# A change to a kernel

A Trainium2 kernel in raw Bass. Each change is traced through the code before it is run; then its result is given, and at the end why.

## The inputs

The reference program's inputs, by name, type and shape:

~~~text
x: float32 [6250, 64]
src: int32 [200000]
dst: int32 [200000]
edge_attr_16: float32 [200000, 16]
edge_attr_32: float32 [200000, 32]
L0_gnn_msg_w1: float32 [3, 144, 64]
L0_gnn_msg_b1: float32 [3, 64]
L0_gnn_msg_w2: float32 [3, 64, 64]
L0_gnn_msg_b2: float32 [3, 64]
L0_gnn_upd_w: float32 [3, 128, 64]
L0_gnn_upd_b: float32 [3, 64]
L1_gnn_W_f: float32 [160, 64]
L1_gnn_b_f: float32 [64]
L1_gnn_W_s: float32 [160, 64]
L1_gnn_b_s: float32 [64]
L1_gnn_gamma: float32 [64]
L1_gnn_beta: float32 [64]
L3_gnn_u: float32 [256, 64]
L3_gnn_W1: float32 [96, 128]
L3_gnn_b1: float32 [128]
L3_gnn_W2: float32 [192, 64]
L3_gnn_b2: float32 [64]
~~~

## The kernel

This version passes the check below. Parts that the changes do not touch are left out, as marked.

~~~python
from contextlib import ExitStack, contextmanager
import concourse.bass as bass
from concourse import mybir
F32 = mybir.dt.float32
I32 = mybir.dt.int32
BF16 = mybir.dt.bfloat16
FP16 = mybir.dt.float16
FP8 = mybir.dt.float8e4
ALU = mybir.AluOpType
ACT = mybir.ActivationFunctionType
AX = mybir.AxisListType.X
P = 128
N = 6250
E = 200000
D = 64
# ... lines 16 to 22 left out
GT = 4
# ... lines 24 to 28 left out
NRUN = NG * P
CF = E // P
TAIL = E - P * CF
OC = 8
NOCT = -(-(CF + 1) // OC)
C = NOCT * OC
LAST = CF - (NOCT - 1) * OC
assert 0 <= LAST < OC and TAIL > 0 and NOCT % 2 == 0
WB = 52
# ... lines 38 to 44 left out
WC = 7
# ... lines 46 to 50 left out
def build(nc, x, src, dst, ea16, ea32, w1, b1, w2, b2, wu, bu, wf, bf, ws, bs, gamma, beta, v1_in, c1, v2, c2, out):
    ctx = ExitStack()
    def sb(name, shape, dt=F32):
        return ctx.enter_context(nc.sbuf_tensor(name, shape, dt))
    stage_sems = [[]]
    def sem(name):
        stage_sems[-1].append(nc.alloc_semaphore(name))
        return stage_sems[-1][-1]
# ... lines 59 to 66 left out
    with ctx:
        by_src = dram("by_src", [NS, RW])
        by_dst = dram("by_dst", [2 * NRUN, RUN_W])
        spread_g = dram("spread_g", [NRUN, GT * 2 * D])
# ... lines 71 to 102 left out
        gate_bias = sb("gate_bias", [P, 2, D])
        gb = sb("gb", [P, 2, D])
        wgate = sb("wgate", [P, 4 * D])
        table_bias = sb("table_bias", [P, LAYERS, 2, D])
        wge_diag = sb("wge_diag", [P, 4 * 2 * D])
# ... lines 108 to 118 left out
        stage = sb("stage", [P, WC, P])
        stage_t = sb("stage_t", [P, WC, P])
        small = sb("small", [P, 4, NW])
        small_i = sb("small_i", [P, NW], I32)
        banks = [ctx.enter_context(nc.psum_tensor(f"bank{i}", [P, 512], F32)) for i in range(7)]
        bank_bf = ctx.enter_context(nc.psum_tensor("bank_bf", [P, 1024], BF16))
# ... lines 125 to 129 left out
        def then(dve, ins):
            vector_count[0] += 1
            ins.then_inc(vector_step, 1)
            dve.wait_ge(vector_step, vector_count[0])
        def rolling(eng, steps, width, last_lag, tick):
# ... lines 135 to 137 left out
                def part(lag):
                    s = i * width + (k - lag)
                    if isinstance(i, int) and not 0 <= s < steps:
                        return None
                    return (k - lag) % width, s, i * width + (k - lag + 1), i + ((k - lag) // width + 1)
# ... lines 143 to 150 left out
        def at_least(eng, s, value, scale=1):
            if isinstance(value, int) and value <= 0:
                return
            eng.wait_ge(s, value * scale)
# ... lines 155 to 164 left out
        b2left = kept.enter_context(nc.sbuf_tensor("b2left", [1, 2, LAYERS, 8 * D], F32))
# ... lines 166 to 168 left out
        def ob(name, shape, dt=F32):
            return order.enter_context(nc.sbuf_tensor(name, shape, dt))
# ... lines 171 to 189 left out
        before = ob("before", [P, 4, NW])
# ... lines 191 to 196 left out
        def window_hots(dve, to, first):
            cols = iota_b[:, 0:WB].rearrange("p (a q r) -> p a q r", a=1, r=4).broadcast_to([P, 2 * OC, WB // 4, 4])
# ... lines 199 to 212 left out
        hots_ready, hots_read, counted = sem("hots_ready"), sem("hots_read"), sem("counted")
# ... lines 214 to 220 left out
        with ExitStack() as stack:
# ... lines 222 to 256 left out
            def _(sp):
# ... lines 258 to 269 left out
                for l in range(LAYERS):
                    for e in range(2):
                        half = slice(e * D, (e + 1) * D)
# ... lines 273 to 303 left out
            def _(act):
                rows = NS // P
# ... lines 306 to 311 left out
            def _(dve):
# ... lines 313 to 365 left out
                for o in (1, 0):
# ... lines 367 to 371 left out
                    dve.tensor_scalar(base4[:, o, :], win4[:, o, :], float(P), None, ALU.mult).then_inc(win4_ready, 1)
# ... lines 373 to 376 left out
                then(dve, dve.tensor_tensor(starts[:, 1, :], flip_ps, starts[:, 0, :], ALU.subtract))
                for t in tables:
                    dve.tensor_copy(t[0:NW, 0, 1, :], starts[:, 1, :])
                then(dve, dve.tensor_copy(tables[0][0:NW, 0, 0, :], place[0][0:NW, :]))
                for t in tables:
                    dve.tensor_tensor(t[0:NW, 1, 1, :], starts[:, 1, :], t[0:NW, 0, 1, :], ALU.subtract)
                then(dve, dve.tensor_tensor(tables[0][0:NW, 1, 0, :], place[0][0:NW, :], tables[0][0:NW, 0, 0, :],
                                            ALU.subtract))
            @block.tensor
            def _(pe):
# ... lines 387 to 401 left out
                pe.sem_inc(counted, 1)
# ... lines 403 to 407 left out
                    pe.matmul(ends_ps[:, o * NW:(o + 1) * NW], lhsT=chunks_wide[:, o, :], rhs=upto[:], start=True, stop=True)
                pe.matmul(base_ps, lhsT=upper[0:NW, 0:NW], rhs=chunks[:], start=True, stop=True).then_inc(based, 1)
                pe.wait_ge(starts_ready, 1)
# ... lines 411 to 419 stand in the diff
                mats += [wtab[:, l, 0:D], wtab[:, l, D:], we[:, l, :], wm2[:, l, :], wupd[:, 0, l, :], wupd[:, 1, l, :]]
            for k, m in enumerate(mats):
                last = dve.tensor_reduce(wmean[0:m.shape[0], k:k + 1], m, AX, ALU.add)
            then(dve, dve.tensor_reduce(bmean[:], biases[:], AX, ALU.add))
            for k, m in enumerate(mats):
                r = m.shape[0]
                then(dve, dve.tensor_scalar(wmean[0:r, k:k + 1], wmean[0:r, k:k + 1], 1.0 / D, None, ALU.mult))
                last = dve.tensor_scalar(m, m, wmean[0:r, k:k + 1], None, ALU.subtract)
            then(dve, last)
            then(dve, dve.tensor_scalar(bmean[:], bmean[:], 1.0 / D, None, ALU.mult))
            dve.tensor_tensor(biases[:], biases[:], bmean[:].rearrange("p (k a) -> p k a", a=1).broadcast_to(
                [P, 3 * LAYERS, D]), ALU.subtract).then_inc(centred, 1)
# ... lines 432 to 434 left out
            for q in range(3):
# ... lines 436 to 439 left out
                then(dve, dve.tensor_copy(piece, left))
                rest = b2left[:, q, :, :].rearrange("p l (a f) -> p l a f", a=8)
                then(dve, dve.tensor_tensor(rest, left, piece, ALU.subtract))
                left = rest
# ... lines 444 to 456 left out
        def sorting(name, shape, dt=F32):
            return sort_stack.enter_context(nc.sbuf_tensor(name, shape, dt))
        def sort_edges():
            WS = 4
# ... lines 461 to 489 left out
            with nc.Block() as block:
                @block.sync
                def _(sp):
                    def load(h, i):
                        at_least(sp, copied[h], 3 * i)
                        cols = bass.ds((WS * i + h) * OC, OC)
                        sp.dma_start(st16[h][:], e16_c[:, cols, :]).then_inc(staged[h], 16)
# ... lines 497 to 503 left out
                    cols = slice((steps - 1) * OC, (steps - 1) * OC + LAST)
# ... lines 505 to 520 left out
                def _(act):
# ... lines 522 to 532 left out
                    def tick(part):
# ... lines 534 to 545 left out
                        if p := part(3):
# ... lines 547 to 549 left out
                            cols = bass.ds(st * OC, OC)
# ... lines 551 to 584 left out
                def _(dve):
                    def pick(h, n, u):
                        m = 2 * (n - 1) + u + 1
                        dve.wait_ge(s["looked"], m)
                        hot = hots[h][:].rearrange("p (c a o) w -> p c a o w", a=1, o=2)[:, 4 * u:4 * u + 4, :, 1, 0:NW]
# ... lines 590 to 657 left out
                def _(pe):
# ... lines 659 to 679 left out
                    def compare(h, u, t):
                        cols = hots_t[h][:, 4 * u * P:4 * (u + 1) * P]
# ... lines 682 to 731 left out
        def move_runs():
            MG = 4
            W = 4
            steps = NG // MG
            def mb(name, shape, dt=F32, slots=1):
                return [moving.enter_context(nc.sbuf_tensor(f"{name}{k}", shape, dt)) for k in range(slots)]
# ... lines 738 to 754 left out
            s = {n: sem(f"move_{n}") for n in ("ids", "past", "here", "noted", "targets", "aimed", "next", "own", "key",
                                               "hot", "blank", "turned", "hot_t", "e16", "e32", "e16_turned", "e32_turned", "e16_side", "e32_side", "at")}
# ... lines 757 to 816 left out
                                act.sem_inc(s["at"], 1)
# ... lines 818 to 839 left out
                                pe.sem_inc(s["at"], 1)
# ... lines 841 to 899 left out
                            dve.sem_inc(s["at"], 1)
# ... lines 901 to 926 left out
        S = NEAR[:, :, 0:D]
# ... lines 928 to 930 left out
        WA = 4
        WB8 = 8
# ... lines 933 to 940 left out
        state = NEAR[:].rearrange("p w f -> p (w f)")
        TILE = 2 * GT * D
        hot = [state[:, h * TILE:(h + 1) * TILE].bitcast(BF16).rearrange("p (t n) -> p t n", n=P) for h in range(WB8)]
        far_in = [state[:, (WB8 + h) * TILE:(WB8 + h + 1) * TILE].rearrange("p (t f) -> p t f", f=D) for h in range(WA)]
# ... lines 945 to 950 left out
            s = {n: sem(f"{n}_a{l}") for n in ("near", "expanded", "act_out", "dve_out")}
# ... lines 952 to 958 left out
                def tiles(name, shape, dt=F32):
                    return [stack.enter_context(nc.sbuf_tensor(f"{name}{h}_a{l}", shape, dt)) for h in range(WU)]
# ... lines 961 to 971 left out
                    def tick(part):
                        if p := part(0):
                            h, st, n, nth = p
                            at_least(sp, s["expanded"], 4 * (n - WU))
                            sp.dma_start(hot_of[h][:].bitcast(BF16).rearrange("p (g j) n -> p g (j n)", g=UG),
                                         hots[:, bass.ds(UG * st, UG), :]).then_inc(hot_in[h], 16)
                            sp.dma_start(e_of[h][:], e_rows[:, bass.ds(UG // 2 * st, UG // 2), :]).then_inc(hot_in[h], 16)
# ... lines 979 to 1006 left out
                    def tick(part):
                        if p := part(0):
                            h, st, n, nth = p
                            w = window_ids(mybir.EngineType.Pool, 1, UG * st, UG)
                            at_least(pool, s["expanded"], 4 * (n - WU))
                            for g in range(UG):
                                pool.tensor_copy(near_of[h][:, g, :, :], NEAR_FAR[:, bass.ds(w[g], 1), 1, :, :]
                                                 .rearrange("p a q f -> p (a q) f")).then_inc(s["near"], 1)
# ... lines 1015 to 1017 left out
                    def tick(part):
                        if p := part(1):
                            h, st, n, nth = p
                            at_least(act, written[h], 16 * (nth - 1))
                            for r in (0, 1):
                                act.wait_ge(s["expanded"], 4 * (n - 1) + r + 1)
                                act.activation(pair_rows(h, r), quad(h, r), ACT.Copy).then_inc(s["act_out"], 1)
                        if p := part(2):
                            h, st, n, nth = p
                            act.wait_ge(s["act_out"], 2 * n)
                            act.wait_ge(s["dve_out"], 2 * n)
                            act.dma_start(rows[:, bass.ds(UG * st, UG), :],
                                          rows_of[h][:].rearrange("p k (g f) -> p (k g) f", g=2)).then_inc(written[h], 16)
# ... lines 1031 to 1035 left out
                    def tick(part):
                        if p := part(1):
                            h, st, n, nth = p
                            at_least(dve, written[h], 16 * (nth - 1))
                            for r in (2, 3):
                                dve.wait_ge(s["expanded"], 4 * (n - 1) + r + 1)
                                dve.tensor_copy(pair_rows(h, r), quad(h, r)).then_inc(s["dve_out"], 1)
# ... lines 1043 to 1081 left out
            def ring(h, nth):
                return 2 * nth - (h < WA)
# ... lines 1084 to 1091 left out
            def top(x_):
                return x_[:].bitcast(BF16)[:, :, 1:2 * D:2]
# ... lines 1094 to 1152 left out
                        pool.tensor_copy(gather_ids[k][:], run_ids[:, bass.ds(2 * first_step, 2 * WA)]).then_inc(s["ids"], 1)
# ... lines 1154 to 1173 left out
                            pool.tensor_copy(hot_wide[h % WA], hot[h][:, SPLIT:, :]).then_inc(s["hot_wide"], 1)
# ... lines 1175 to 1262 left out
                            act.sem_inc(s["at"], 1)
# ... lines 1264 to 1329 left out
                            pe.sem_inc(s["at"], 1)
# ... lines 1331 to 1369 left out
        def node_sweep(l, far=None, loads=None):
# ... lines 1371 to 1379 left out
            with ExitStack() as stack:
                def tiles(name, shape, dt=F32, slots=2):
                    return [stack.enter_context(nc.sbuf_tensor(f"{name}{h}_n{l}", shape, dt)) for h in range(slots)]
# ... lines 1383 to 1424 left out
                def _(pe):
# ... lines 1426 to 1432 left out
                    def tables(to, weights, i):
                        at, nw = windows_of(i)
                        for k in range(0, nw, 2):
                            for e in range(min(2, nw - k)):
                                half = slice(e * D, (e + 1) * D)
# ... lines 1438 to 1440 left out
                    def tick(part):
                        if update and (i := part(LU)) is not None:
# ... lines 1443 to 1446 left out
                            for k in range(0, nw, 2):
                                for q, side in enumerate((h_t, acc_t)):
                                    for e in range(min(2, nw - k)):
                                        half = slice(e * D, (e + 1) * D)
# ... lines 1451 to 1473 left out
                def _(act):
                    def tick(part):
                        if update and (i := part(LU)) is not None:
                            at, nw = windows_of(i)
                            cols, deep = (nw + 1) // 2, min(nw, 2) * D
# ... lines 1479 to 1483 left out
                        if (i := part(LB)) is not None:
                            at, nw = windows_of(i)
                            cols, deep = (nw + 1) // 2, min(nw, 2) * D
# ... lines 1487 to 1635 left out
        def arrived(eng, dma_sems, h, nth, parts=1):
            eng.wait_ge(dma_sems[h], nth * 16 * parts)
        def spread_gate():
            steps = NG // UG
            s = {n: sem(f"gate_spread_{n}") for n in ("near", "expanded", "act_out", "dve_out", "at")}
            hot_in = [sem(f"gate_spread_hot_in{h}") for h in range(WU)]
            written = [sem(f"gate_spread_written{h}") for h in range(WU)]
            hots_t = dst_hots_t.rearrange("(p g) s -> p g s", p=P)
            rows = spread_g.rearrange("(p g) f -> p g f", p=P)
            quads = [banks[k][:] for k in range(7)] + [bank_bf[:].bitcast(F32)]
            with ExitStack() as stack:
                def tiles(name, shape, dt=F32):
                    return [stack.enter_context(nc.sbuf_tensor(f"gate_{name}{h}", shape, dt)) for h in range(WU)]
# ... lines 1649 to 1659 left out
                def _(sp):
                    def tick(part):
                        if p := part(0):
                            h, st, n, nth = p
                            at_least(sp, s["expanded"], UG * (n - WU))
                            sp.dma_start(hot_of[h][:].bitcast(BF16).rearrange("p (g j) n -> p g (j n)", g=UG),
                                         hots_t[:, bass.ds(UG * st, UG), :]).then_inc(hot_in[h], 16)
                    rolling(sp, steps, WU, 0, tick)
                @block.tensor
                def _(pe):
                    def tick(part):
                        if p := part(1):
                            h, st, n, nth = p
                            arrived(pe, hot_in, h, nth)
                            for g in range(UG):
                                pe.wait_ge(s["near"], UG * (n - 1) + g + 1)
                                at_least(pe, s["dve_out" if g % 2 else "act_out"], 2 * (n - 3) + g // 2 + 1)
                                pe.sem_inc(s["at"], 1)
# ... lines 1678 to 1686 left out
                def _(pool):
                    def tick(part):
                        if p := part(0):
                            h, st, n, nth = p
                            w = window_ids(mybir.EngineType.Pool, 0, UG * st, UG)
                            at_least(pool, s["expanded"], UG * (n - 2))
                            for g in range(UG):
                                pool.tensor_copy(near_of[h % 2][:, g, :, :], GATEB[:, bass.ds(w[g], 1), :, :]
                                                 .rearrange("p a q f -> p (a q) f")).then_inc(s["near"], 1)
                    rolling(pool, steps, WU, 0, tick)
                @block.scalar
                def _(act):
                    def tick(part):
                        if p := part(1):
                            h, st, n, nth = p
                            at_least(act, written[h], 16 * (nth - 1))
                            for g in range(0, UG, 2):
                                act.wait_ge(s["expanded"], UG * (n - 1) + g + 1)
                                act.activation(rows_of[h][:, g, :], quads[UG * (h % 2) + g], ACT.Copy).then_inc(s["act_out"], 1)
                        if p := part(2):
                            h, st, n, nth = p
                            act.wait_ge(s["act_out"], 2 * n)
                            act.wait_ge(s["dve_out"], 2 * n)
                            act.dma_start(rows[:, bass.ds(UG * st, UG), :], rows_of[h][:]).then_inc(written[h], 16)
                    rolling(act, steps, WU, 2, tick)
# ... lines 1712 to 1714 left out
                def _(dve):
                    def tick(part):
                        if p := part(1):
                            h, st, n, nth = p
                            at_least(dve, written[h], 16 * (nth - 1))
                            for g in range(1, UG, 2):
                                dve.wait_ge(s["expanded"], UG * (n - 1) + g + 1)
                                dve.tensor_copy(rows_of[h][:, g, :], quads[UG * (h % 2) + g]).then_inc(s["dve_out"], 1)
                    rolling(dve, steps, WU, 1, tick)
# ... lines 1724 to 1732 stand in the diff
            hots = src_hots.rearrange("(p g) s -> p g s", p=P)
# ... lines 1734 to 1741 stand in the diff
                hot = [state[:, h * TILE // 2:(h + 1) * TILE // 2].bitcast(FP8).rearrange("p (t n) -> p t n", n=P)
                       for h in range(WB8)]
                hot_t = tiles("hot_t", [P, 2 * GT, P], FP8, WA)
                OF = 2 * 3 * 2 * D // 2
# ... lines 1746 to 1760 stand in the diff
                def top(x_):
                    return x_[:].bitcast(BF16)[:, :, 1:2 * D:2]
                def half(x_, k):
                    return x_[:].rearrange("p g (j k f) -> p (g j) k f", k=2, f=D)[:, :, k, :]
                def ring(h, nth):
                    return 2 * nth - (h < WA)
                @block.sync
                def _(sp):
                    def tick(part):
                        if p := part(0):
                            h, st, n, nth = p
                            at_least(sp, s["near"], 2 * (n - WA))
                            sp.dma_start(by_group(hot_t[h % WA]), hots_t[:, bass.ds(2 * st, 2), :]).then_inc(near_in[h % WA], 16)
                            sp.dma_start(e_t[h % WA][:], e_rows[:, bass.ds(2 * st, 2), :]).then_inc(near_in[h % WA], 16)
                            w = window_ids(mybir.EngineType.SP, 1, 2 * st, 2)
                            for g in range(2):
# ... lines 1777 to 1840 stand in the diff
                            pe.wait_ge(near_in[h % WA], 32 * ring(h, nth))
                            pe.wait_ge(near_of_in[h % WA], 32 * ring(h, nth))
                            at_least(pe, s["z"], n - 2)
                            pair = BH[2 * (h % 2):2 * (h % 2) + 2]
                            W64 = 4 * D
                            for g in range(2):
                                for a in range(2):
                                    rows64 = slice(64 * a, 64 * (a + 1))
                                    pe.matmul(pair[a][:, W64 * g:W64 * (g + 1)], lhsT=e_t[h % WA][rows64, g, :],
                                              rhs=wge_diag[rows64, W64 * a:W64 * (a + 1)], start=g == 0, stop=False,
                                              skip_group_check=True)
                            for a in range(2):
                                for g in range(2):
                                    for t in range(2):
                                        at = W64 * g + 2 * D * t
                                        for q in range(3):
                                            last = pe.matmul(pair[a][:, at:at + 2 * D],
                                                             lhsT=hot_t[h % WA][:, g * GT + 2 * a + t, :],
# ... lines 1859 to 1865 stand in the diff
                    def add_row(n, h, w, g):
                        row = ACC[:, bass.ds(w[g], 1), :].rearrange("p a f -> p (a f)")
                        mark = s["acc_added" if g else "acc_first"]
                        at_least(dve, mark, n - 1)
                        if g:
                            dve.wait_ge(s["acc_first"], n)
                        else:
# ... lines 1873 to 1947 stand in the diff
        GATEB = gate.enter_context(nc.sbuf_tensor("GATEB", [P, NW, 3, 2 * D], BF16))
        with new_stage():
            node_sweep(LAYERS, GATEB, load_own_runs)
# ... lines 1951 to 1956 left out
        def settle(name, batch):
            s = {n: sem(f"{name}_{n}") for n in (
                "node_sums", "node_means", "mean_ps", "acc_centre", "valid", "acc_square", "part", "var_ps", "bn_root", "bn_rec",
                "scale", "with_h", "with_beta", "scaled", "x_next", "zeroed", "x_sum", "x_mean", "centre", "square", "size", "root",
                "rec", "h", "top", "rest", "middle", "last")}
            mean, size = small[:, 0, :], small[:, 1, :]
            mean_ps, var_ps, scale_ps = (banks[k][:, 0:D] for k in range(3))
# ... lines 1964 to 1972 left out
            with nc.Block() as block:
                if batch:
                    @block.tensor
                    def _(pe):
                        pe.wait_ge(s["node_means"], 1)
                        pe.matmul(mean_ps, lhsT=ones[:], rhs=bn[:, 0, :], start=True, stop=True).then_inc(s["mean_ps"], 1)
                        for i in range(NWC):
                            pe.wait_ge(s["part"], i + 1)
                            last = pe.matmul(var_ps, lhsT=ones[:], rhs=stage[:, i, 0:D], start=i == 0, stop=i == NWC - 1)
                        last.then_inc(s["var_ps"], 1)
                @block.vector
                def _(dve):
                    if batch:
                        dve.tensor_reduce(bn[:, 0, :], ACC[:].rearrange("p w f -> p f w"), AX, ALU.add).then_inc(s["node_sums"], 1)
                        dve.wait_ge(s["node_sums"], 1)
                        dve.tensor_scalar(bn[:, 0, :], bn[:, 0, :], 1.0 / N, None, ALU.mult).then_inc(s["node_means"], 1)
                        dve.wait_ge(s["mean_ps"], 1)
                        for i in range(NWC):
                            dve.tensor_tensor(ACC[:, rows_of(i), :], ACC[:, rows_of(i), :], over(mean_ps),
                                              ALU.subtract).then_inc(s["acc_centre"], 1)
                        dve.wait_ge(s["acc_centre"], NWC)
                        dve.tensor_scalar(ACC[:, NW - 1, :], ACC[:, NW - 1, :], valid[:, 0:1], None, ALU.mult).then_inc(s["valid"], 1)
# ... lines 1995 to 2001 left out
                        dve.tensor_tensor(scale_ps, bn[:, 1, :], gb[:, 0, :], ALU.mult).then_inc(s["scale"], 1)
                        dve.wait_ge(s["scale"], 1)
                        dve.wait_ge(s["valid"], 1)
                    def tick(part):
                        if (i := part(1)) is not None:
                            dve.wait_ge(s["square"], i + 1)
                            dve.tensor_reduce(size[:, rows_of(i)], S[:, rows_of(i), :], AX, ALU.add).then_inc(s["size"], 1)
                        if (i := part(0)) is not None:
                            if batch:
                                dve.tensor_tensor(ACC[:, rows_of(i), :], ACC[:, rows_of(i), :], over(scale_ps),
                                                  ALU.mult).then_inc(s["scaled"], 1)
# ... lines 2013 to 2016 left out
                        if (i := part(1)) is not None:
                            dve.wait_ge(s["root"], i + 1)
                            dve.reciprocal(size[:, rows_of(i)], size[:, rows_of(i)]).then_inc(s["rec"], 1)
                            dve.wait_ge(s["rec"], i + 1)
                            dve.wait_ge(s["centre"], i + 1)
                            dve.scalar_tensor_tensor(out=H[:, rows_of(i), :], in0=H[:, rows_of(i), :], scalar=0.0,
                                                     in1=by_window(size[:, rows_of(i)]), op0=ALU.max,
                                                     op1=ALU.mult).then_inc(s["h"], 1)
# ... lines 2025 to 2045 left out
                def _(act):
# ... lines 2047 to 2054 left out
                    def tick(part):
                        if (i := part(1)) is not None:
                            act.wait_ge(s["size"], i + 1)
                            act.activation(size[:, rows_of(i)], size[:, rows_of(i)], ACT.Sqrt, bias=eps[:],
                                           scale=1.0 / D).then_inc(s["root"], 1)
# ... lines 2060 to 2089 left out
        def ab(name, shape, dt=F32, slots=1):
            return [sums.enter_context(nc.sbuf_tensor(f"{name}{h}", shape, dt)) for h in range(slots)]
        def spread_pass(name):
            steps = NG // UG
            s = {n: sem(f"{name}_spread_{n}") for n in ("near", "expanded", "act_out", "dve_out", "at")}
            hot_in = [sem(f"{name}_hot_in{h}") for h in range(WU)]
# ... lines 2096 to 2098 left out
            rows = spread_f.rearrange("(p g) f -> p g f", p=P)
            HALF = UG * GT // 2
            with ExitStack() as stack:
                def tiles(tile, shape, dt=F32):
                    return [stack.enter_context(nc.sbuf_tensor(f"{name}_{tile}{h}", shape, dt)) for h in range(WU)]
# ... lines 2104 to 2109 left out
                    def tick(part):
                        if p := part(0):
                            h, st, n, nth = p
                            at_least(sp, s["expanded"], 2 * (n - WU))
                            sp.dma_start(hot_of[h][:].bitcast(BF16).rearrange("p (g j) n -> p g (j n)", g=UG),
                                         hots[:, bass.ds(UG * st, UG), :]).then_inc(hot_in[h], 16)
# ... lines 2116 to 2125 left out
                                pe.sem_inc(s["at"], 1)
# ... lines 2127 to 2135 left out
                    def tick(part):
                        if p := part(0):
                            h, st, n, nth = p
                            w = window_ids(mybir.EngineType.Pool, 1, UG * st, UG)
                            at_least(pool, s["expanded"], 2 * (n - WU))
                            for g in range(UG):
                                pool.tensor_copy(near_of[h][:, g, :, :], NEAR_FAR[:, bass.ds(w[g], 1), 0, :, :]
                                                 .rearrange("p a q f -> p (a q) f")).then_inc(s["near"], 1)
# ... lines 2144 to 2146 left out
                    def tick(part):
                        if p := part(1):
                            h, st, n, nth = p
                            at_least(act, written[h], 16 * (nth - 1))
                            act.wait_ge(s["expanded"], 2 * n - 1)
                            act.activation(rows_of[h][:, 0, :], halves[2 * h], ACT.Copy).then_inc(s["act_out"], 1)
                        if p := part(2):
                            h, st, n, nth = p
                            act.wait_ge(s["act_out"], n)
                            act.wait_ge(s["dve_out"], n)
                            act.dma_start(rows[:, bass.ds(UG * st, UG), :],
                                          rows_of[h][:].rearrange("p k (g f) -> p (k g) f", g=UG // 2)).then_inc(written[h], 16)
# ... lines 2159 to 2163 left out
                    def tick(part):
                        if p := part(1):
                            h, st, n, nth = p
                            at_least(dve, written[h], 16 * (nth - 1))
                            dve.wait_ge(s["expanded"], 2 * n)
                            dve.tensor_copy(rows_of[h][:, 1, :], halves[2 * h + 1]).then_inc(s["dve_out"], 1)
                    rolling(dve, steps, WU, 1, tick)
        def sum_pass(name, with_edges):
            steps = NG // UG
            s = {n: sem(f"{name}_{n}") for n in ("ids", "acc_ps", "whole", "rest", "second", "last", "ones_e", "rest_e", "last_e")}
            acc_added = [sem(f"{name}_acc_added{g}") for g in range(UG)]
            hot_in = [sem(f"{name}_dst_hot_in{h}") for h in range(WU)]
# ... lines 2176 to 2179 left out
            with ExitStack() as stack:
                def tiles(tile, shape, dt=F32, slots=WU):
                    return [stack.enter_context(nc.sbuf_tensor(f"{name}_{tile}{h}", shape, dt)) for h in range(slots)]
# ... lines 2183 to 2187 left out
                rest = [x_.rearrange("p (t f) -> p t f", f=D) for x_ in (banks[6][:], bank_bf[:].bitcast(F32))]
# ... lines 2189 to 2191 left out
                ids = tiles("ids", [P, 2 * UG], I32, 2)
# ... lines 2193 to 2197 left out
                def top(x_):
                    return x_[:].bitcast(BF16)[:, :, 1:2 * D:2]
# ... lines 2200 to 2213 left out
                        pool.tensor_copy(ids[k][:], run_ids[:, bass.ds(UG * first_step, 2 * UG)]).then_inc(s["ids"], 1)
# ... lines 2215 to 2338 left out
            def tiles(name, shape, dt=F32, slots=2):
                return [stack.enter_context(nc.sbuf_tensor(f"out_{name}{h}", shape, dt)) for h in range(slots)]
# ... lines 2341 to 2403 left out
                def tick(part):
                    if (i := part(0)) is not None:
                        at, nw = windows_of(i)
                        cols, deep = (nw + 1) // 2, min(nw, 2) * D
                        act.wait_ge(s["h_turned"], i + 1)
                        at_least(act, s["product"], i - 1)
                        act.activation(h_t[i % 2][0:deep, 0:cols, :].rearrange("p k n -> p (k n)"), h_ps[0:deep, 0:cols * P],
                                       ACT.Copy).then_inc(s["h_t"], 1)
                        act.wait_ge(s["low_turned"], i + 1)
                        low = min(nw, 4)
                        act.activation(sums_t[i % 2][:, 0:low, :].rearrange("p k n -> p (k n)"), low_ps[0:SW, 0:low * P],
                                       ACT.Copy).then_inc(s["low_t"], 1)
# ... lines 2416 to 2472 left out
~~~

## The check

Each version is built for the chip and then run in the instruction-level simulator with its race detector on. The run must end, and the outputs must be finite and agree with the reference within bounds. A version can fail by a data race, a semaphore race, a deadlock, NaN or inf, wrong values, a read of memory that it has not written, or a refusal by the build. The simulator fills memory that was never written with NaN and refuses most reads of bytes that still belong to an earlier tile.

## Change 1, to the kernel above

~~~diff
--- before.py
+++ after.py
@@ -411,9 +411,6 @@
                 pe.transpose(flip_ps, starts[:, 1, :], ident[0:NW, 0:NW]).then_inc(starts_flipped, 1)
         def centre_weights(dve):
             dve.wait_ge(weights_in, n_weights[0])
-            for part in (wgate[:, 0:D], wgate[:, 2 * D:3 * D], gate_bias[:, 0, :],
-                         wge_diag[:].rearrange("p (t k f) -> p t k f", t=4, k=2)[:, :, 0, :]):
-                then(dve, dve.tensor_scalar(part, part, -1.0, None, ALU.mult))
             dve.memset(table_bias[:], 0.0)
             mats = []
             for l in range(LAYERS):
@@ -1724,9 +1721,9 @@
         def gate_pass():
             steps = NG // 2
             s = {n: sem(f"gate_{n}") for n in (
-                "ids", "near", "z_low", "z", "abs", "exps", "log_f", "log_s", "soft_f", "soft_s", "sig", "m", "rest", "piece2", "piece2_v",
-                "acc_ps", "acc_first", "acc_added", "at")}
-            far_ready = [sem(f"gate_far_ready{h}") for h in range(WA)]
+                "ids", "near", "z_low", "z", "sig", "size", "exp", "log", "soft", "m", "rest", "piece2", "piece2_v",
+                "hot_wide", "acc_ps", "acc_first", "acc_added", "at")}
+            far_ready = [sem(f"gate_far_ready{h}") for h in range(WB8)]
             near_in = [sem(f"gate_near_in{h}") for h in range(WA)]
             near_of_in = [sem(f"gate_near_of_in{h}") for h in range(WA)]
             hot_in = [sem(f"gate_hot_in{h}") for h in range(WB8)]
@@ -1734,8 +1731,8 @@
             hots_t = src_hots_t.rearrange("(p g) s -> p g s", p=P)
             e_rows = src_e32_t.rearrange("(p g) s -> p g s", p=P)
             BH, BA = banks[0:4], banks[4:6]
-            log_f, log_s = (x_.rearrange("p (t f) -> p t f", f=D) for x_ in (banks[6][:], bank_bf[:].bitcast(F32)))
-            LOW = GT
+            soft = [x_.rearrange("p (t f) -> p t f", f=D) for x_ in (banks[6][:], bank_bf[:].bitcast(F32))]
+            NARROW, LOW = 6, 3
             with ExitStack() as stack:
                 def tiles(name, shape, dt=F32, slots=2):
                     return [stack.enter_context(nc.sbuf_tensor(f"gate_{name}{h}", shape, dt)) for h in range(slots)]
@@ -1746,15 +1743,17 @@
                 near_of = [state[:, WB8 * TILE // 2 + h * OF:WB8 * TILE // 2 + (h + 1) * OF].bitcast(BF16)
                            .rearrange("p (g q f) -> p g q f", g=2, q=3) for h in range(WA)]
                 e_t = tiles("e_t", [P, 2, P], F32, WA)
-                far_in = tiles("far_in", [P, 2, GT * 2 * D], F32, WA)
+                z = tiles("z", [P, 2, GT * 2 * D], F32, WB8)
                 ids = tiles("ids", [P, 2 * WA], I32)
-                z = tiles("z", [P, 2, GT * 2 * D])
-                soft = tiles("soft", [P, 2, GT * 2 * D])
-                soft_f = stage[:].rearrange("p j f -> p (j f)")[:, 0:TILE].rearrange("p (t f) -> p t f", f=D)
-                sig = stage_t[:].rearrange("p j f -> p (j f)")[:, 0:TILE].rearrange("p (t f) -> p t f", f=D)
+                WIDE = WB8 * TILE // 2 + WA * OF
+                WT = (2 * GT - NARROW) * P
+                hot_wide = [state[:, WIDE + h * WT:WIDE + (h + 1) * WT].rearrange("p (j n) -> p j n", n=P)
+                            for h in range(WA)]
+                exps = [x_[:].rearrange("p j f -> p (j f)")[:, 0:TILE].rearrange("p (t f) -> p t f", f=D)
+                        for x_ in (stage, stage_t)]
                 m = tiles("m", [P, 2 * GT, D], F32, WA)
-                rest = tiles("rest", [P, 2 * GT, D])
-                piece2 = tiles("piece2", [P, 2 * GT, D], BF16)
+                rest = tiles("rest", [P, NARROW, D])
+                piece2 = tiles("piece2", [P, NARROW, D], BF16)
                 block = stack.enter_context(nc.Block())
                 def by_group(x_):
                     return x_[:].bitcast(BF16).rearrange("p (g j) n -> p g (j n)", g=2)
@@ -1777,64 +1776,69 @@
                                 sp.dma_start(near_of[h % WA][:, g, :, :].rearrange("p q f -> p (q f)"),
                                              NEARB[:, bass.ds(w[g], 1), :, :].rearrange("p a q f -> p (a q f)")
                                              ).then_inc(near_of_in[h % WA], 16)
-                        if p := part(0):
+                        if p := part(4):
                             h, st, n, nth = p
                             at_least(sp, s["acc_ps"], n - WB8)
                             sp.dma_start(by_group(hot[h]), hots[:, bass.ds(2 * st, 2), :]).then_inc(hot_in[h], 16)
-                    rolling(sp, steps, WB8, 0, tick)
+                    rolling(sp, steps, WB8, 4, tick)
                 @block.gpsimd
                 def _(pool):
                     def take_ids(k, first_step):
                         pool.tensor_copy(ids[k][:], own_runs[:, bass.ds(2 * first_step, 2 * WA)]).then_inc(s["ids"], 1)
                     def gather(h, g):
                         pool.indirect_dma_start(
-                            out=far_in[h % WA][:, g, :], out_offset=None, in_=spread_g,
+                            out=z[h][:, g, :], out_offset=None, in_=spread_g,
                             in_offset=bass.IndirectOffsetOnAxis(
                                 ap=ids[h // WA][:, 2 * (h % WA) + g:2 * (h % WA) + g + 1], axis=0),
-                        ).then_inc(far_ready[h % WA], 16)
+                        ).then_inc(far_ready[h], 16)
                     def tick(part):
                         if p := part(0):
                             h, st, n, nth = p
                             if h % WA == 0:
                                 pool.wait_ge(s["ids"], ring(h, nth))
-                            at_least(pool, s["z"], n - WA)
+                            at_least(pool, s["m"], n - WB8)
                             pool.sem_inc(turn, 1)
                             gather(h, 0)
-                        if p := part(5):
+                        if p := part(8):
                             h, st, n, nth = p
                             pool.wait_ge(s["m"], n)
                             at_least(pool, s["acc_ps"], n - 2)
-                            pool.tensor_tensor(rest[h % 2][:], m[h % WA][:], top(m[h % WA]), ALU.subtract).then_inc(s["rest"], 1)
+                            pool.tensor_tensor(rest[h % 2][:], m[h % WA][:, 0:NARROW, :], top(m[h % WA])[:, 0:NARROW, :],
+                                               ALU.subtract).then_inc(s["rest"], 1)
                         if p := part(0):
                             h, st, n, nth = p
                             if h % WA == WA - 1 and not (isinstance(st, int) and st + 1 >= steps):
+                                at_least(pool, s["z"], n - WA)
                                 take_ids(1 - h // WA, st + 1)
                             pool.sem_inc(turn, 1)
                             gather(h, 1)
-                        if p := part(5):
+                        if p := part(8):
                             h, st, n, nth = p
                             pool.wait_ge(s["rest"], n)
                             pool.tensor_tensor(piece2[h % 2][:, LOW:, :], rest[h % 2][:, LOW:, :], top(rest[h % 2])[:, LOW:, :],
                                                ALU.subtract).then_inc(s["piece2"], 1)
                     take_ids(0, 0)
-                    rolling(pool, steps, WB8, 5, tick)
+                    rolling(pool, steps, WB8, 8, tick)
                 @block.tensor
                 def _(pe):
                     def tick(part):
-                        if p := part(6):
+                        if p := part(9):
                             h, st, n, nth = p
                             pe.wait_ge(hot_in[h], 16 * nth)
+                            pe.wait_ge(s["hot_wide"], n)
                             pe.wait_ge(s["piece2"], n)
                             pe.wait_ge(s["piece2_v"], n)
                             at_least(pe, s["acc_added"], n - 2)
                             pe.sem_inc(s["at"], 1)
                             rows = (top(m[h % WA]), top(rest[h % 2]), piece2[h % 2][:])
-                            for g in range(2):
-                                for j in range(GT):
-                                    for q in range(3):
-                                        last = pe.matmul(BA[h % 2][:, g * D:(g + 1) * D], lhsT=hot[h][:, g * GT + j, :],
-                                                         rhs=rows[q][:, g * GT + j, :], start=(j == 0 and q == 0),
-                                                         stop=(j == GT - 1 and q == 2))
+                            for t in range(NARROW):
+                                g = t // GT
+                                for q in range(3):
+                                    last = pe.matmul(BA[h % 2][:, g * D:(g + 1) * D], lhsT=hot[h][:, t, :], rhs=rows[q][:, t, :],
+                                                     start=t % GT == 0 and q == 0, stop=t == GT - 1 and q == 2)
+                            for t in range(NARROW, 2 * GT):
+                                last = pe.matmul(BA[h % 2][:, D:2 * D], lhsT=hot_wide[h % WA][:, t - NARROW, :],
+                                                 rhs=m[h % WA][:, t, :], start=t == GT, stop=t == 2 * GT - 1)
                             last.then_inc(s["acc_ps"], 1)
                         if p := part(1):
                             h, st, n, nth = p
@@ -1859,7 +1863,7 @@
                                                              rhs=near_of[h % WA][:, g, q, :],
                                                              start=False, stop=q == 2, skip_group_check=True)
                                 last.then_inc(s["near"], 1)
-                    rolling(pe, steps, WB8, 6, tick)
+                    rolling(pe, steps, WB8, 9, tick)
                 @block.vector
                 def _(dve):
                     then(dve, dve.memset(ACC[:], 0.0))
@@ -1873,75 +1877,76 @@
                             at_least(dve, s["acc_added"], n - 1)
                         dve.tensor_tensor(row, row, BA[h % 2][:, g * D:(g + 1) * D], ALU.add).then_inc(mark, 1)
                     def tick(part):
-                        add = part(7)
+                        add = part(10)
                         if add:
                             w = window_ids(mybir.EngineType.DVE, 1, 2 * add[1], 2)
-                        if p := part(4):
-                            h, st, n, nth = p
-                            dve.wait_ge(s["log_f"], n)
-                            at_least(dve, s["sig"], n - 1)
-                            dve.scalar_tensor_tensor(out=soft_f, in0=half(z[h % 2], 0), scalar=0.0, in1=log_f,
-                                                     op0=ALU.max, op1=ALU.add).then_inc(s["soft_f"], 1)
+                        if p := part(7):
+                            h, st, n, nth = p
+                            dve.wait_ge(s["log"], n)
+                            dve.scalar_tensor_tensor(out=soft[h % 2], in0=half(z[h], 1), scalar=0.0, in1=soft[h % 2],
+                                                     op0=ALU.max, op1=ALU.add).then_inc(s["soft"], 1)
                         if add:
                             dve.wait_ge(s["acc_ps"], add[2])
                             add_row(add[2], add[0], w, 0)
-                        if p := part(4):
-                            h, st, n, nth = p
-                            dve.wait_ge(s["log_s"], n)
-                            dve.scalar_tensor_tensor(out=log_s, in0=half(z[h % 2], 1), scalar=0.0, in1=log_s,
-                                                     op0=ALU.max, op1=ALU.add).then_inc(s["soft_s"], 1)
-                        if add:
-                            add_row(add[2], add[0], w, 1)
                         if p := part(2):
                             h, st, n, nth = p
-                            dve.wait_ge(far_ready[h % WA], 32 * ring(h, nth))
-                            at_least(dve, s["soft_s"], n - 2)
+                            dve.wait_ge(far_ready[h], 32 * nth)
                             for a in range(2):
                                 dve.wait_ge(s["near"], 2 * (n - 1) + a + 1)
                                 cols = slice(4 * D * a, 4 * D * (a + 1))
-                                dve.tensor_tensor(z[h % 2][:, :, cols],
+                                dve.tensor_tensor(z[h][:, :, cols],
                                                   BH[2 * (h % 2) + a][:].rearrange("p (g f) -> p g f", g=2),
-                                                  far_in[h % WA][:, :, cols], ALU.add).then_inc(s["z" if a else "z_low"], 1)
-                        if p := part(5):
+                                                  z[h][:, :, cols], ALU.add).then_inc(s["z" if a else "z_low"], 1)
+                        if p := part(7):
+                            h, st, n, nth = p
+                            dve.wait_ge(s["sig"], n)
+                            dve.wait_ge(s["soft"], n)
+                            at_least(dve, s["acc_ps"], n - WA)
+                            dve.tensor_tensor(m[h % WA][:], soft[h % 2], half(z[h], 0), ALU.mult).then_inc(s["m"], 1)
+                        if add:
+                            add_row(add[2], add[0], w, 1)
+                        if p := part(8):
                             h, st, n, nth = p
                             dve.wait_ge(s["rest"], n)
                             at_least(dve, s["acc_ps"], n - 2)
                             dve.tensor_tensor(piece2[h % 2][:, 0:LOW, :], rest[h % 2][:, 0:LOW, :], top(rest[h % 2])[:, 0:LOW, :],
                                               ALU.subtract).then_inc(s["piece2_v"], 1)
-                        if p := part(4):
-                            h, st, n, nth = p
-                            dve.wait_ge(s["sig"], n)
-                            dve.wait_ge(s["soft_s"], n)
-                            at_least(dve, s["acc_ps"], n - WA)
-                            dve.tensor_tensor(m[h % WA][:], log_s, sig, ALU.mult).then_inc(s["m"], 1)
-                    rolling(dve, steps, WB8, 7, tick)
+                    rolling(dve, steps, WB8, 10, tick)
                 @block.scalar
                 def _(act):
-                    act.preload_act_table_set("natural_log_exp_and_others")
-                    def tick(part):
-                        if p := part(4):
-                            h, st, n, nth = p
-                            act.wait_ge(s["exps"], n)
-                            at_least(act, s["soft_f"], n - 1)
-                            act.activation(log_f, half(soft[h % 2], 0), ACT.Ln, bias=1.0).then_inc(s["log_f"], 1)
-                            at_least(act, s["m"], n - 1)
-                            act.activation(log_s, half(soft[h % 2], 1), ACT.Ln, bias=1.0).then_inc(s["log_s"], 1)
-                        if p := part(3):
+                    def gates(p):
+                        h, st, n, nth = p
+                        act.wait_ge(s["z_low"], n)
+                        act.wait_ge(s["z"], n)
+                        act.activation(half(z[h], 0), half(z[h], 0), ACT.Sigmoid).then_inc(s["sig"], 1)
+                    def tick(part):
+                        late, mid, early = part(5), part(4), part(3)
+                        if mid and mid[0] % 4 == 2:
+                            gates(mid)
+                            gates(early)
+                        if p := part(6):
                             h, st, n, nth = p
                             act.wait_ge(s["z_low"], n)
                             act.wait_ge(s["z"], n)
-                            at_least(act, s["log_s"], n - 2)
-                            act.activation(soft[h % 2][:], z[h % 2][:], ACT.Abs).then_inc(s["abs"], 1)
-                        if p := part(4):
-                            h, st, n, nth = p
-                            act.wait_ge(s["soft_f"], n)
-                            at_least(act, s["m"], n - 1)
-                            act.activation(sig, soft_f, ACT.Exp, scale=-1.0).then_inc(s["sig"], 1)
-                        if p := part(3):
-                            h, st, n, nth = p
-                            act.wait_ge(s["abs"], n)
-                            act.activation(soft[h % 2][:], soft[h % 2][:], ACT.Exp, scale=-1.0).then_inc(s["exps"], 1)
-                    rolling(act, steps, WB8, 4, tick)
+                            at_least(act, s["log"], n - 2)
+                            act.activation(exps[h % 2], half(z[h], 1), ACT.Abs).then_inc(s["size"], 1)
+                            act.wait_ge(s["size"], n)
+                            act.activation(exps[h % 2], exps[h % 2], ACT.Exp, scale=-1.0).then_inc(s["exp"], 1)
+                        if p := part(7):
+                            h, st, n, nth = p
+                            act.wait_ge(hot_in[h], 16 * nth)
+                            at_least(act, s["acc_ps"], n - WA)
+                            act.sem_inc(s["at"], 1)
+                            act.activation(hot_wide[h % WA], hot[h][:, NARROW:, :], ACT.Copy).then_inc(s["hot_wide"], 1)
+                        if p := part(6):
+                            h, st, n, nth = p
+                            act.wait_ge(s["exp"], n)
+                            at_least(act, s["m"], n - 2)
+                            act.activation(soft[h % 2], exps[h % 2], ACT.Ln, bias=1.0).then_inc(s["log"], 1)
+                        if late and late[0] % 4 == 0:
+                            gates(late)
+                            gates(mid)
+                    rolling(act, steps, WB8, 7, tick)
         def load_own_runs(sp):
             sp.dma_start(own_runs[:], slot_rows[1][:, :, HERE].bitcast(I32), allow_slow_non_contiguous=True).then_inc(own_in, 16)
         gate = ExitStack()
~~~

### Trace

1. The hunks, in order.
 - `centre_weights`: the loop negating `wgate[:, 0:D]`, `wgate[:, 2 * D:3 * D]`, `gate_bias[:, 0, :]` and the k=0 half of `wge_diag` goes.
 - Names: semaphores renamed, `hot_wide` added, `far_ready` grows from `WA` to `WB8`. `soft` is now two PSUM banks (`banks[6]`, `bank_bf`). `NARROW, LOW = 6, 3`.
 - Tiles: `z` has 8 slots and takes over `far_in`; `hot_wide` lies in `state`; `exps` lie in `stage` and `stage_t`; `rest` and `piece2` shrink to 6 rows.
 - SP: `hot` is loaded at lag 4.
 - Pool: gathers write `z[h]` and wait on `m`; `rest`/`piece2` move to lag 8.
 - PE: sums move to lag 9 with six three-piece tiles and two fp32 tiles.
 - DVE: soft and m at lag 7, piece2 at 8, adds at 10.
 - ACT: `Sigmoid` in place in batches, Abs/Exp/Ln at lag 6, the `hot_wide` copy at lag 7.

2. Does dropping the signs change values? Before, half 0 of z was negated, and exp(-softplus(-z)) gave the sigmoid. Now `ACT.Sigmoid` acts on the unnegated half 0. The removed list covered both weight blocks, bias and edge weights, so all terms flip together. Half 1 still becomes max(z,0)+ln(1+exp(-|z|)). The product is unchanged in meaning. The removed `then` calls carried their own count, and the DVE's wait on `weights_in` still precedes `centred`.

3. Space. Before: `far_in` 4×4096, `z` 2×4096, `soft` 2×4096, together 32768 bytes per partition. Now `z` is 8×4096 = 32768. `rest` and `piece2` shrink. No growth.

4. Does `hot_wide` overlap anything in `state`? `TILE` is 512 words, so `hot` takes 8×256 = 2048 words. `near_of` takes 4×384 = 1536, giving `WIDE` = 3584. `WT` is 2×128 = 256, four slots, ending at 4608. The edge pass already slices `state` to 12×512 = 6144, so the view is long enough, and the ranges are disjoint.

5. Who writes `hot_wide` before PE reads it? `act.wait_ge(hot_in[h], 16 * nth)` precedes the Copy, and PE has `pe.wait_ge(s["hot_wide"], n)`. Rewriting slot s%4 waits `at_least(act, s["acc_ps"], n - WA)`. `hot[h]` is reloaded only after `acc_ps` reaches n-8, which itself required that ACT copy. Ordered both ways.

6. The z slots. For step 8 (n=9, slot 0) Pool waits `m` ≥ 1. The m of step 0 waited `sig` and `soft`; soft waited `log`, which followed `exp` and `size`. Every reader of old z is therefore done. DVE waits `far_ready[h]` ≥ 32·nth; the next two gathers into that slot follow m, so they cannot supply early counts. The Trainium skill's DMA page warns that two DMAs sharing a semaphore are safe only at the full total, and 32·nth is that total. In-place z reads and writes the same elements.

7. Was the `ids` protection lost with the old wait on `z`? Before overwriting the other ids tile there is now `at_least(pool, s["z"], n - WA)`. At slot 3, step 11 (n=12), the value is 8, so steps 0 to 7 have been consumed, and the tile being replaced served steps 4 to 7. Closed by that line.

8. PSUM. Ln(s) writes `soft[s%2]` after `m` ≥ n-2, so the last reader of that bank is done. DVE soft waits `log`, and m waits `soft`. ACT can work on step s+1 meanwhile in the other bank. `scalar_tensor_tensor` has one PSUM input and fp32 output: legal.

9. `exps`, `rest`, `piece2`, `m`. Abs waits `log` ≥ n-2 before reusing `exps[h % 2]`; Exp waits `size`; Ln waits `exp`. `rest` waits `acc_ps` ≥ n-2, and that sum waited both piece2 semaphores, covering every reader. Pool writes rows 3:6 and DVE 0:3 of `piece2`, all six rows. `m[h % WA]` waits `acc_ps` ≥ n-4.

10. Accumulation flags. t=0..3 form g=0, start at t=0, stop at t=3,q=2. t=4 starts g=1 after g=0 is finished, so clearing the bank's bits harms nothing. t=5 follows, then t=6,7 fp32 with `start=t == GT` false and stop at 7. Operands of those two are both fp32. `acc_added` ≥ n-2 guards reuse of BA.

11. ACT batches by hand, tick T handling step T-lag. Tick 5: late is slot 0, mid slot 1, both gated at the end. Tick 6: mid slot 2, early slot 3, gated at the start. Tick 9 and 10 do slots 4,5 and 6,7. Each step appears once and in step order, so counting `sig` to n is valid. m(0) is at DVE tick 7. At the end, could `gates(early)` get None? It is paired with an even slot, so only an odd number of steps would break it. `NG`'s value is left out; `move_runs` and the spread divide it by group sizes (`MG = 4`) with no visible remainder, consistent with even steps.

12. Deadlock? In tick T: ACT's earliest need is z(T-3), made at DVE tick T-1; Ln needs m(T-8), DVE T-1; `hot_wide` needs hot(T-7), SP T-3, and acc(T-11), PE T-2. DVE needs log(T-7), ACT T-1; near(T-2), PE T-1; acc(T-10), PE T-1; rest(T-8), Pool in tick T. Pool in tick T needs m(T-8), DVE T-1; acc(T-10), PE T-1; z(T-4), DVE T-2. PE needs hot_wide(T-9), piece2(T-9) and acc_added(T-11), all from earlier ticks. SP needs near(T-4), PE T-3, and acc(T-12), PE T-3. The only same-tick edge is Pool to DVE, and Pool does not wait back in that tick. No cycle.

13. Lags of 8, 9 and 10 exceed or equal width 8. `part` computes `(k - lag) // width + 1`: k=0, lag 10 gives -1, so nth = i-1 and slot 6, which is right arithmetic. Whether `rolling` peels enough first trips for lag 10 is in left-out lines. With a symbolic i, `at_least` emits the wait anyway: SP at i=1, k=0, lag 4 has n=5 and value -3; ACT's `acc_ps` has n=2 and -2. If the dynamic loop starts at i=1, these are negative register thresholds. The printed lines decide neither point.

14. Table sets. The preload goes, and `Sigmoid` lies in another set than Exp and Ln. The Trainium skill's ScalarE page says a load is normally placed before each activation needing one, at about 2.7 µs per switch; batching four steps fits that. This costs time, not values.

15. Weighing. Every new buffer has a writer wait and a reuse wait, and the cross-engine order is acyclic. The riskiest new access is the gather straight into `z[h]`, closed by `at_least(pool, s["m"], n - WB8)`. What remains is the unseen peeling in `rolling` for lags past 8 and negative thresholds. The forecast is a pass.

Verdict before the run: it passes the check (chance of passing: 76 in 100).

### Result

The version passed the check.

## Why change 1 passed

A near version failed with a data race:

~~~text
RaceCondition: Single-core race (core 0)
WRITE(gate_ids0) without proper synchronization with prior op READ(gate_ids0) that updates gate_far_ready0 to 16, but this WRITE only waited on gate_far_ready0 >= 0 since its last clear or decrement (1020 increments before that are not counted).
Prior Instruction I-33459 :  PL DMACopy out=[dt.float32@gate_z0_set:[[1024, 128], [1, 512]]] in=[dt.float32@spread_g_set:[[512, 58368], [1, 512]], dt.int32@gate_ids0_set:[[8, 128], [1, 1]], R[Pool_last_index_33457]] queue=qPoolDynamic mode=Copy oob_is_err=True cce_op=AluOpType.bypass single_packet=False ant_dge_precooked=False  update:S[gate_far_ready0]+=16
[cut]
~~~

From that version to this one (the hunks that bear on the fault; 8 others are left out):

~~~diff
--- before.py
+++ after.py
@@ -1799,9 +1804,10 @@
                             pool.wait_ge(s["m"], n)
                             at_least(pool, s["acc_ps"], n - 2)
-                            pool.tensor_tensor(rest[h % 2][:], m[h % WA][:, 0:GT, :], top(m[h % WA])[:, 0:GT, :],
+                            pool.tensor_tensor(rest[h % 2][:], m[h % WA][:, 0:NARROW, :], top(m[h % WA])[:, 0:NARROW, :],
                                                ALU.subtract).then_inc(s["rest"], 1)
                         if p := part(0):
                             h, st, n, nth = p
                             if h % WA == WA - 1 and not (isinstance(st, int) and st + 1 >= steps):
+                                at_least(pool, s["z"], n - WA)
                                 take_ids(1 - h // WA, st + 1)
                             pool.sem_inc(turn, 1)
~~~

The place most easily broken was the reuse of the `ids` tiles. The gathers run asynchronously and read their indices from `ids[h // WA]`. `take_ids(1 - h // WA, st + 1)` rewrites the other tile at slots 3 and 7.

In the kernel before the change, `at_least(pool, s["z"], n - WA)` stood ahead of every gather, because `far_in` had four slots. With z in eight slots that wait became `at_least(pool, s["m"], n - WB8)`. At slot 7, n=8, it asks only m ≥ 0, for which `at_least` emits no wait, while `ids[0]` served steps 0 to 3.

The passing version restores the `z` wait directly before `take_ids`. There it demands z ≥ 4. DVE adds z only after `dve.wait_ge(far_ready[h], 32 * nth)`, so both gathers of steps 0 to 3 have completed.

The near version lacks that line. Its message names a write of `gate_ids0` against I-33459, the gather into `gate_z0` that reads `gate_ids0`, with the write having waited only on `gate_far_ready0 >= 0`. The deciding rule, that an index tile may be rewritten only after the gather's completion count is known, is in the message; the Trainium skill's DMA page likewise makes the completion semaphore the author's ordering.

On a chip. No chip run of this version is shown, and a pass in the simulator leaves that open.

The trace in hindsight. The forecast was right, and step 7 decided it: at n=12 the wait is 8, and the replaced tile served steps 4 to 7, as recounted. It left implicit the link through `far_ready[h]`. Step 11's doubt about parity closes: the message prints 58368 rows of `spread_g`, so NG is 456 and the steps number 228, which is even. Step 13 rested on left-out lines of `rolling`; the pass settles its peeling and thresholds for the simulator only. Step 15 ranked the gather into `z[h]` as riskiest, though the near run broke at `ids`.

To carry over. When a change gives a gathered tile more slots and relaxes the wait before the gather, check whether that wait also protected the gather's index tile, and that the index rewrite still follows the gathers' full completion count.
